# A change to a kernel

A Trainium2 kernel in raw Bass. Each change is traced through the code before it is run; then its result is given, and at the end why.

## The inputs

From the reference program:

~~~python
kernel_name = 'mk_rec_standalone_d1_rec_r8_c379e7'
_drawn_inputs = setup_inputs
def setup_inputs(seed: int=0):
    np.random.seed(seed)
    _w = jnp.asarray
    def _rec_inputs():
        import jax
        import jax.numpy as jnp
        _rk = jax.random.key(seed)
        r_x = -0.000292821 + 1.00034 * jax.random.normal(jax.random.fold_in(_rk, 1), (512, 64, 32), jnp.float32)
        return r_x
    r_x = _rec_inputs()
    def _L0_rec_setup():
        import jax, jax.numpy as jnp
        import numpy as np
        B, F, E = (256, 64, 32)
        H1, H2 = (64, 64)
        def _cin_layer(x0, hidden, W, b, n_fields, h_prev):
            Wr = W.reshape(W.shape[0], n_fields, h_prev)
            z = jnp.einsum('ofh,bef,beh->boe', Wr, x0, hidden) + b[:, None]
            return jax.nn.relu(z)
        key = jax.random.key(seed)
        k_x, k_w1, k_b1, k_w2, k_b2 = jax.random.split(key, 5)
        x = jax.random.normal(k_x, (B, F, E), dtype=jnp.float32)
        lim1 = float(np.sqrt(6.0 / (F * F + 2 * H1)))
        W1 = jax.random.uniform(k_w1, (2 * H1, F * F), jnp.float32, -lim1, lim1)
        b1 = jnp.zeros((2 * H1,), jnp.float32)
        lim2 = float(np.sqrt(6.0 / (F * H1 + H2)))
        W2 = jax.random.uniform(k_w2, (H2, F * H1), jnp.float32, -lim2, lim2)
        b2 = jnp.zeros((H2,), jnp.float32)
        return {'x': x, 'W1': W1, 'b1': b1, 'W2': W2, 'b2': b2}
    _L0_rec_all = _L0_rec_setup()
    _L0_rec_in = {k: v for k, v in _L0_rec_all.items() if k in ('W1', 'b1', 'W2', 'b2')}
    del _L0_rec_all
    return {'r_x': r_x, 'L0_rec_W1': _L0_rec_in['W1'], 'L0_rec_b1': _L0_rec_in['b1'], 'L0_rec_W2': _L0_rec_in['W2'], 'L0_rec_b2': _L0_rec_in['b2']}
def setup_inputs(seed=0):
    import zlib
    import numpy as np
    out = dict(_drawn_inputs(seed))
    spreads = {'L0_rec_b1': (0.0, 0.1), 'L0_rec_b2': (0.0, 0.1)}
    factors = {}
    for name, (base, spread) in spreads.items():
        noise = np.random.default_rng([zlib.crc32(name.encode()), seed]).standard_normal(out[name].shape)
        drawn = base * np.exp(spread * noise) if base else spread * noise
        out[name] = jnp.asarray(drawn.astype(out[name].dtype))
    for name, factor in factors.items():
        out[name] = (out[name] * factor).astype(out[name].dtype)
    return out
~~~

## The kernel

This version passes the check below.

~~~python
import concourse.bass as bass
from concourse import mybir
from contextlib import ExitStack
F = 64
O1, O2 = 128, 64
E = 32
W = 512
BT = W // E
NT = 8
NC1, NC2 = 2, 4
G = 4
NA = NC1 * NT // G
HG = NT // G
NB = (NC2 - 1) * HG
NP = HG
RING = 5
SLOTS = 3
LEAD = NA
STEP = NA + NB
AFTER_B = 4
def build(nc, turned, dup, w1, w1_swapped, w2, partner, b1, b2, out_direct, out_second):
    f32 = mybir.dt.float32
    ALU = mybir.AluOpType
    ACT = mybir.ActivationFunctionType
    AX = mybir.AxisListType
    tiles = turned.shape[0]
    LOOPS = (tiles - 2) // SLOTS
    assert 1 + SLOTS * LOOPS == tiles - 1 and STEP % RING == 0
    ctx = ExitStack()
    with ctx:
        def sb(name, shape):
            return ctx.enter_context(nc.sbuf_tensor(name, shape, f32))
        def pb(name, shape):
            return ctx.enter_context(nc.psum_tensor(name, shape, f32))
        def sem(name):
            return ctx.enter_context(nc.semaphore(name))
        R = sb("R", [128, SLOTS, NT, W])
        V = sb("V", [128, SLOTS, NC1, W])
        far = sb("far", [32, SLOTS, 2, W])
        w1_sb = sb("w1_sb", [128, NC1 * NT + 1, O1])
        w1_sw = sb("w1_sw", [128, NC1 * NT + 1, O1])
        w2_sb = sb("w2_sb", [128, NC2 * NT, O2])
        partner_sb = sb("partner_sb", [128, 1])
        b1_sb = sb("b1_sb", [O1, 1])
        b2_sb = sb("b2_sb", [2 * O2, 1])
        z = sb("z", [128, RING, G, W])
        zp = sb("zp", [128, NP, G, W])
        zs = sb("zs", [32, SLOTS, W])
        hid = sb("hid", [128, W])
        Hd = sb("Hd", [128, SLOTS, W])
        direct = sb("direct", [64, W])
        second = sb("second", [128, W // 2])
        sum_direct = sb("sum_direct", [64, tiles, BT])
        sum_second = sb("sum_second", [128, tiles, BT // 2])
        Vp = pb("Vp", [128, NC1, W])
        Hp = pb("Hp", [128, NC2 - 1, W])
        acc1 = pb("acc1", [O1, W])
        acc2 = pb("acc2", [2 * O2, W])
        w1_loaded = sem("w1_loaded")
        w2_loaded = sem("w2_loaded")
        w1_ready = sem("w1_ready")
        r_loaded = [sem(f"r_loaded{s}") for s in range(SLOTS)]
        v_loaded = [sem(f"v_loaded{s}") for s in range(SLOTS)]
        v_ready = sem("v_ready")
        h_ready = sem("h_ready")
        hid_ready = sem("hid_ready")
        hd_loaded = sem("hd_loaded")
        direct_ready = sem("direct_ready")
        second_ready = sem("second_ready")
        direct_summed = sem("direct_summed")
        second_summed = sem("second_summed")
        z_made = sem("z_made")
        z_used = sem("z_used")
        zp_made = sem("zp_made")
        zp_used = sem("zp_used")
        zs_made = sem("zs_made")
        stored = sem("stored")
        block = ctx.enter_context(nc.Block())
        def tile(n, k):
            return SLOTS * n + k
        def times(n, k, count, more=0):
            return n * (SLOTS * count) + (k * count + more)
        def is_first(n, k):
            return isinstance(n, int) and (n, k) == (0, 0)
        def rounds(n, k):
            return n + k // SLOTS + 1
        def ahead(n, k):
            return 0 if isinstance(n, int) and tile(n, k) == tiles - 1 else NA
        def a_group(n, k, a):
            return times(n, k - 1, STEP, LEAD + a)
        def b_group(n, k, b):
            return times(n, k, STEP, LEAD + ahead(n, k) + b)
        def steps(engine, step):
            step(0, 0)
            with engine.Fori(0, LOOPS) as n:
                for k in range(1, 1 + SLOTS):
                    step(n, k)
        @block.sync
        def _(sp):
            def addresses(n, k):
                at = (times(n, k, 160 * W), times(n, k, 160 * W, 32 * W), times(n, k, 156 * W))
                return at if isinstance(n, int) else tuple(sp.snap(v) for v in at)
            def load(n, k, at):
                s = k % SLOTS
                sp.dma_start(V[:, s, :, :],
                             bass.AP(tensor=dup.tensor, offset=at[0],
                                     ap=[[W, 128], [32 * W, NC1], [1, W]])).then_inc(v_loaded[s], 16)
                sp.dma_start(far[:, s, :, :],
                             bass.AP(tensor=dup.tensor, offset=at[1],
                                     ap=[[2 * W, 32], [64 * W, 2], [1, W]])).then_inc(v_loaded[s], 16)
                sp.dma_start(R[:, s, :, :],
                             bass.AP(tensor=turned.tensor, offset=at[2],
                                     ap=[[W, 128], [4 * W, NT], [1, W]])).then_inc(r_loaded[s], 16)
            def reload(n, k):
                at = addresses(n, k)
                sp.wait_ge(z_used, b_group(n, k - SLOTS, NB))
                load(n, k, at)
            sp.dma_start(w1_sb[:], w1).then_inc(w1_loaded, 16)
            sp.dma_start(w1_sw[:], w1_swapped).then_inc(w1_loaded, 16)
            sp.dma_start(b1_sb[:], b1).then_inc(w1_loaded, 16)
            sp.dma_start(partner_sb[:], partner).then_inc(w1_loaded, 16)
            load(0, 0, addresses(0, 0))
            load(0, 1, addresses(0, 1))
            sp.dma_start(w2_sb[:], w2).then_inc(w2_loaded, 16)
            sp.dma_start(b2_sb[:], b2).then_inc(w2_loaded, 16)
            load(0, 2, addresses(0, 2))
            loads = (tiles - SLOTS) // SLOTS
            with sp.Fori(1, 1 + loads) as n:
                for k in range(SLOTS):
                    reload(n, k)
            for k in range((tiles - SLOTS) % SLOTS):
                reload(1 + loads, k)
            sp.wait_ge(direct_summed, tiles)
            sp.dma_start(out_direct, sum_direct[:]).then_inc(stored, 16)
            sp.wait_ge(second_summed, tiles)
            sp.dma_start(out_second, sum_second[:]).then_inc(stored, 16)
            sp.wait_ge(stored, 32)
        @block.scalar
        def _(act):
            def copy_v(n, k):
                act.wait_ge(v_loaded[k % SLOTS], 32 * rounds(n, k))
                nc.scalar.activation(Vp[:], V[:, k % SLOTS, :, :], ACT.Copy).then_inc(v_ready, 1)
            def turn_h(n, k):
                act.wait_ge(hd_loaded, times(n, k + 1, 32))
                s = k % SLOTS
                for c in range(1, NC2):
                    size = 64 if c == 2 else 32
                    for q in range(0, 128, size):
                        to = (q + 32 * c) % 128
                        last = nc.scalar.activation(Hp[to:to + size, c - 1, :], Hd[q:q + size, s, :], ACT.Copy)
                last.then_inc(h_ready, 1)
            def take_z1(n, k, done):
                act.wait_ge(z_used, done)
                j = tile(n, k)
                act.wait_ge(hd_loaded, times(n, k, 32))
                nc.scalar.activation(hid[64:128, :], acc1[64:128, :], ACT.Relu,
                                     bias=b1_sb[64:128, :]).then_inc(hid_ready, 1)
                act.wait_ge(direct_summed, j)
                nc.scalar.activation(direct[:], acc1[0:64, :], ACT.Relu,
                                     bias=b1_sb[0:64, :]).then_inc(direct_ready, 1)
                act.wait_ge(hid_ready, j + 1)
                for r in range(2):
                    act.dma_start(Hd[r::2, k % SLOTS, :], hid[64:128, :]).then_inc(hd_loaded, 16)
            def take_z2(n, k):
                act.wait_ge(z_used, b_group(n, k, NB))
                nc.scalar.activation(second[:], acc2[:, 0:W // 2], ACT.Relu,
                                     bias=b2_sb[:]).then_inc(second_ready, 1)
            def step(n, k):
                act.wait_ge(z_made, LEAD if is_first(n, k) else a_group(n, k, NA))
                copy_v(n, k + 1)
                if not is_first(n, k):
                    act.wait_ge(z_made, b_group(n, k - 1, NB))
                turn_h(n, k)
                if not is_first(n, k):
                    take_z2(n, k - 1)
                take_z1(n, k + 1, a_group(n, k + 1, NA))
            act.wait_ge(w1_loaded, 64)
            copy_v(0, 0)
            take_z1(0, 0, LEAD)
            act.wait_ge(w2_loaded, 32)
            steps(act, step)
            n, k = LOOPS, 1
            act.wait_ge(z_made, b_group(n, k - 1, NB))
            turn_h(n, k)
            take_z2(n, k - 1)
            act.wait_ge(second_summed, tile(n, k))
            take_z2(n, k)
        @block.vector
        def _(dve):
            def products(group, ring, other, n, k, c, half):
                if not isinstance(group, int) or group >= RING:
                    dve.wait_ge(z_used, group - RING + 1)
                s = k % SLOTS
                nc.vector.tensor_tensor(
                    z[:, ring % RING, :, :], other.unsqueeze(1).to_broadcast([128, G, W]),
                    R[:, s, half * G:(half + 1) * G, :], ALU.mult).then_inc(z_made, 1)
            def layer1(n, k, first, ring):
                dve.wait_ge(r_loaded[k % SLOTS], 16 * rounds(n, k))
                dve.wait_ge(v_ready, tile(n, k) + 1)
                for a in range(NA):
                    products(first + a, ring + a, Vp[:, NC1 - 1 - a // HG, :], n, k, a // HG, a % HG)
            def sum_z1(n, k):
                j = tile(n, k)
                dve.wait_ge(direct_ready, j + 1)
                nc.vector.tensor_reduce(sum_direct[:, bass.ds(j, 1), :].rearrange("p o b -> p (o b)"),
                                        direct[:].rearrange("p (b e) -> p b e", e=E),
                                        AX.X, ALU.add).then_inc(direct_summed, 1)
            def sum_z2(n, k):
                j = tile(n, k)
                dve.wait_ge(second_ready, j + 1)
                nc.vector.tensor_reduce(sum_second[:, bass.ds(j, 1), :].rearrange("p o b -> p (o b)"),
                                        second[:].rearrange("p (b e) -> p b e", e=E),
                                        AX.X, ALU.add).then_inc(second_summed, 1)
            def layer2(n, k):
                dve.wait_ge(h_ready, tile(n, k) + 1)
                for b in range(NB):
                    if b == AFTER_B:
                        sum_z1(n, k)
                        if not is_first(n, k):
                            sum_z2(n, k - 1)
                    products(b_group(n, k, b), LEAD + ahead(n, k) + b, Hp[:, b // HG, :], n, k, 1 + b // HG, b % HG)
            def step(n, k):
                layer1(n, k + 1, a_group(n, k + 1, 0), LEAD)
                layer2(n, k)
            dve.wait_ge(w1_loaded, 64)
            nc.vector.tensor_tensor(w1_sb[:, 1:, :], w1_sb[:, 1:, :], w1_sw[:, 1:, :], ALU.add).then_inc(w1_ready, 1)
            nc.vector.scalar_tensor_tensor(out=w1_sb[:, 0, :], in0=w1_sw[:, 0, :], scalar=partner_sb[:, 0:1],
                                           in1=w1_sb[:, 0, :], op0=ALU.mult, op1=ALU.add).then_inc(w1_ready, 1)
            layer1(0, 0, 0, 0)
            steps(dve, step)
            n, k = LOOPS, 1
            layer2(n, k)
            sum_z2(n, k)
        @block.gpsimd
        def _(pool):
            def far_products(n, k):
                pool.wait_ge(v_loaded[k % SLOTS], 32 * rounds(n, k))
                s = k % SLOTS
                nc.gpsimd.tensor_tensor(zs[:, s, :], far[:, s, 0, :], far[:, s, 1, :],
                                        ALU.mult).then_inc(zs_made, 1)
            def layer2(n, k):
                s = k % SLOTS
                pool.wait_ge(r_loaded[s], 16 * rounds(n, k))
                pool.wait_ge(hd_loaded, times(n, k + 1, 32))
                for g in range(NP):
                    if not is_first(n, k):
                        pool.wait_ge(zp_used, times(n, k - 1, NP, g + 1))
                    nc.gpsimd.tensor_tensor(
                        zp[:, g, :, :], Hd[:, s, :].unsqueeze(1).to_broadcast([128, G, W]),
                        R[:, s, g * G:(g + 1) * G, :], ALU.mult).then_inc(zp_made, 1)
            def step(n, k):
                far_products(n, k + 1)
                layer2(n, k)
            far_products(0, 0)
            steps(pool, step)
            layer2(LOOPS, 1)
        @block.tensor
        def _(pe):
            def layer1(n, k, first, ring):
                j = tile(n, k)
                pe.wait_ge(zs_made, j + 1)
                if not is_first(n, k):
                    pe.wait_ge(direct_ready, j)
                nc.tensor.matmul(acc1[:], w1_sb[0:32, NC1 * NT, :], zs[:, k % SLOTS, :],
                                 start=True, stop=False)
                for a in range(NA):
                    pe.wait_ge(z_made, first + a + 1)
                    for g in range(G):
                        last = nc.tensor.matmul(acc1[:], w1_sb[:, a * G + g, :], z[:, (ring + a) % RING, g, :],
                                                start=False, stop=(a == NA - 1 and g == G - 1))
                    last.then_inc(z_used, 1)
            def contract2(kt, products, first, final):
                for half in range(2):
                    last = nc.tensor.matmul(acc2[half * O2:(half + 1) * O2, 0:W // 2], w2_sb[:, kt, :],
                                            products[:, half * (W // 2):(half + 1) * (W // 2)],
                                            start=first, stop=final)
                return last
            def layer2(n, k):
                if not is_first(n, k):
                    pe.wait_ge(second_ready, tile(n, k))
                for b in range(NB):
                    pe.wait_ge(z_made, b_group(n, k, b + 1))
                    for g in range(G):
                        last = contract2(NT + b * G + g, z[:, (LEAD + ahead(n, k) + b) % RING, g, :],
                                         b == 0 and g == 0, b == NB - 1 and g == G - 1)
                    last.then_inc(z_used, 1)
                    if b in (2, 4):
                        p = (b - 2) // 2
                        pe.wait_ge(zp_made, times(n, k, NP, p + 1))
                        for g in range(G):
                            last = contract2(p * G + g, zp[:, p, g, :], False, False)
                        last.then_inc(zp_used, 1)
            def step(n, k):
                layer1(n, k + 1, a_group(n, k + 1, 0), LEAD)
                layer2(n, k)
            pe.wait_ge(w1_ready, 2)
            layer1(0, 0, 0, 0)
            pe.wait_ge(w2_loaded, 32)
            steps(pe, step)
            layer2(LOOPS, 1)
def kernel(r_x, L0_rec_W1, L0_rec_b1, L0_rec_W2, L0_rec_b2):
    import numpy as np
    import concourse.bacc as bacc
    from concourse import mybir
    from concourse.bass_utils import run_bass_kernel_spmd as run
    x = np.asarray(r_x)
    tiles = x.shape[0] // BT
    xt = x.reshape(tiles, BT, F, E).transpose(0, 2, 1, 3).reshape(tiles, F, W)
    row = np.arange(128 + 4 * (NT - 1))
    turned = np.ascontiguousarray(xt[:, (row // 2 + row % 2) % F, :])
    dup = np.ascontiguousarray(xt[:, ((np.arange(160) - 32) // 2) % F, :])
    i, r = np.arange(128) // 2, np.arange(128) % 2
    t = np.arange(NT)
    f = (i[:, None] + 2 * t[None, :] + r[:, None]) % F
    h = (i[:, None] - 16 * np.arange(NC2)[None, :]) % F
    ff = np.broadcast_to(f[:, None, :], (128, NC2, NT)).reshape(128, NC2 * NT)
    hh = np.broadcast_to(h[:, :, None], (128, NC2, NT)).reshape(128, NC2 * NT)
    w2 = np.asarray(L0_rec_W2).reshape(O2, F, F)
    w2 = np.ascontiguousarray(w2[:, ff, hh].transpose(1, 2, 0))
    near = np.arange(128) % 32
    f1 = np.concatenate([ff[:, :NC1 * NT], near[:, None]], axis=1)
    h1 = np.concatenate([hh[:, :NC1 * NT], near[:, None] + 32], axis=1)
    w1 = np.asarray(L0_rec_W1).reshape(O1, F, F)
    w1a = np.ascontiguousarray(w1[:, f1, h1].transpose(1, 2, 0))
    w1b = np.ascontiguousarray(w1[:, h1, f1].transpose(1, 2, 0))
    arrays = {
        "turned": turned, "dup": dup, "w1": w1a, "w1_swapped": w1b, "w2": w2,
        "partner": (np.arange(128) % 2).astype(np.float32).reshape(128, 1),
        "b1": np.asarray(L0_rec_b1).reshape(O1, 1).copy(),
        "b2": np.tile(np.asarray(L0_rec_b2).reshape(O2, 1), (2, 1)),
    }
    nc = bacc.Bacc("TRN2", target_bir_lowering=False, num_devices=1)
    f32 = mybir.dt.float32
    args = [nc.dram_tensor(name, a.shape, f32, kind="ExternalInput").ap() for name, a in arrays.items()]
    out_direct = nc.dram_tensor("out_direct", (O2, tiles, BT), f32, kind="ExternalOutput").ap()
    out_second = nc.dram_tensor("out_second", (2 * O2, tiles, BT // 2), f32, kind="ExternalOutput").ap()
    build(nc, *args, out_direct, out_second)
    result = run(nc, [arrays], core_ids=[0]).results[0]
    direct = result["out_direct"].reshape(O2, tiles * BT)
    second = result["out_second"].reshape(2, O2, tiles, BT // 2).transpose(1, 2, 0, 3).reshape(O2, tiles * BT)
    return np.ascontiguousarray(np.concatenate([direct, second], axis=0).T)
~~~

## The check

Each version is built for the chip and then run in the instruction-level simulator with its race detector on. The run must end, and the outputs must be finite and agree with the reference within bounds. A version can fail by a data race, a semaphore race, a deadlock, NaN or inf, wrong values, a read of memory that it has not written, or a refusal by the build. The simulator fills memory that was never written with NaN and refuses most reads of bytes that still belong to an earlier tile. The race detector takes semaphore waits and drains, with what follows from them, as order. Queue order serves between TensorE's matmuls and transposes, except in the row-tile case below; on another engine it does not order a compute instruction's write after an earlier compute instruction's read, whatever the distance. It also counts as data races, when nothing orders them, two engines on one PSUM bank and 32-partition quadrant, reads included; two matmuls from different row tiles of one tiling mode into one bank and quadrant; and two Pool instructions in which different Q7 cores both read or both write the same 16 partitions, the cores being counted from each operand's start partition. A wait on an engine's compute instruction covers its earlier compute instructions. Most reads of SBUF or PSUM bytes last written under another tensor's name are refused, padding included.

## Change 1, to the kernel above

~~~diff
--- before.py
+++ after.py
@@ -8,44 +8,57 @@
 BT = W // E
 NT = 8
 NC1, NC2 = 2, 4
+K1 = NC1 * NT
+SLOTS = 3
+NS = 6
+PAIR = 2
+X_RING, H_RING, L_RING = 3, 6, 6
 G = 4
-NA = NC1 * NT // G
+KW = NS * PAIR
 HG = NT // G
 NB = (NC2 - 1) * HG
 NP = HG
-RING = 5
-SLOTS = 3
-LEAD = NA
-STEP = NA + NB
-AFTER_B = 4
+RING = 3
+STEP = 1 + NB
+PE_1 = [("h", 0), ("h", 1), ("w", 0), ("h", 2), ("l", 0), ("h", 3), ("l", 1), ("h", 4), ("l", 2), ("h", 5),
+        ("l", 3), ("l", 4), ("l", 5), ("far", 0)]
+PE_2 = [("b", 0), ("b", 1), ("p", 0), ("b", 2), ("b", 3), ("p", 1), ("b", 4), ("b", 5)]
+DVE_ORDER = [("x", 0), ("x", 1), ("x", 2), ("w", 0), ("x", 3), ("b", 0), ("x", 4), ("b", 1), ("x", 5), ("b", 2),
+             ("b", 3), ("sums", 0), ("b", 4), ("b", 5)]
 def build(nc, turned, dup, w1, w1_swapped, w2, partner, b1, b2, out_direct, out_second):
     f32 = mybir.dt.float32
+    f32r = mybir.dt.float32r
     ALU = mybir.AluOpType
     ACT = mybir.ActivationFunctionType
     AX = mybir.AxisListType
     tiles = turned.shape[0]
     LOOPS = (tiles - 2) // SLOTS
-    assert 1 + SLOTS * LOOPS == tiles - 1 and STEP % RING == 0
+    assert 1 + SLOTS * LOOPS == tiles - 1
+    assert SLOTS * STEP % RING == 0 and SLOTS * NS % X_RING == 0 and NS % H_RING == 0 and NS % L_RING == 0
     ctx = ExitStack()
     with ctx:
-        def sb(name, shape):
-            return ctx.enter_context(nc.sbuf_tensor(name, shape, f32))
+        def sb(name, shape, dtype=f32):
+            return ctx.enter_context(nc.sbuf_tensor(name, shape, dtype))
         def pb(name, shape):
             return ctx.enter_context(nc.psum_tensor(name, shape, f32))
         def sem(name):
             return ctx.enter_context(nc.semaphore(name))
         R = sb("R", [128, SLOTS, NT, W])
-        V = sb("V", [128, SLOTS, NC1, W])
-        far = sb("far", [32, SLOTS, 2, W])
-        w1_sb = sb("w1_sb", [128, NC1 * NT + 1, O1])
-        w1_sw = sb("w1_sw", [128, NC1 * NT + 1, O1])
+        V = sb("V", [128, NC1, W])
+        far = sb("far", [128, 2, W])
+        w1_hi = sb("w1_hi", [128, KW, O1], f32r)
+        w1_lo = sb("w1_lo", [128, KW, O1], f32r)
+        w1_whole = sb("w1_whole", [128, K1 + 1 - KW, O1])
         w2_sb = sb("w2_sb", [128, NC2 * NT, O2])
         partner_sb = sb("partner_sb", [128, 1])
         b1_sb = sb("b1_sb", [O1, 1])
         b2_sb = sb("b2_sb", [2 * O2, 1])
+        x1 = sb("x1", [128, X_RING, PAIR, W])
+        x1_hi = sb("x1_hi", [128, H_RING, PAIR, W], f32r)
+        x1_lo = sb("x1_lo", [128, L_RING, PAIR, W], f32r)
         z = sb("z", [128, RING, G, W])
         zp = sb("zp", [128, NP, G, W])
-        zs = sb("zs", [32, SLOTS, W])
+        zs = sb("zs", [128, W])
         hid = sb("hid", [128, W])
         Hd = sb("Hd", [128, SLOTS, W])
         direct = sb("direct", [64, W])
@@ -56,11 +69,17 @@
         Hp = pb("Hp", [128, NC2 - 1, W])
         acc1 = pb("acc1", [O1, W])
         acc2 = pb("acc2", [2 * O2, W])
+        z_flat = z[:].rearrange("p r g w -> p (r g w)")
+        w1_raw = z_flat[:, 0:(K1 + 1) * O1].rearrange("p (k o) -> p k o", o=O1)
+        w1_other = z_flat[:, (K1 + 1) * O1:2 * (K1 + 1) * O1].rearrange("p (k o) -> p k o", o=O1)
         w1_loaded = sem("w1_loaded")
         w2_loaded = sem("w2_loaded")
+        w1_summed = sem("w1_summed")
+        w1_rounded = sem("w1_rounded")
         w1_ready = sem("w1_ready")
         r_loaded = [sem(f"r_loaded{s}") for s in range(SLOTS)]
-        v_loaded = [sem(f"v_loaded{s}") for s in range(SLOTS)]
+        far_loaded = [sem(f"far_loaded{s}") for s in range(SLOTS)]
+        v_loaded = sem("v_loaded")
         v_ready = sem("v_ready")
         h_ready = sem("h_ready")
         hid_ready = sem("hid_ready")
@@ -71,25 +90,33 @@
         second_summed = sem("second_summed")
         z_made = sem("z_made")
         z_used = sem("z_used")
+        x_made = sem("x_made")
+        hi_made = sem("hi_made")
+        hi_used = sem("hi_used")
+        lo_made = sem("lo_made")
+        lo_used = sem("lo_used")
         zp_made = sem("zp_made")
         zp_used = sem("zp_used")
         zs_made = sem("zs_made")
+        z1_done = sem("z1_done")
         stored = sem("stored")
         block = ctx.enter_context(nc.Block())
-        def tile(n, k):
-            return SLOTS * n + k
         def times(n, k, count, more=0):
             return n * (SLOTS * count) + (k * count + more)
+        def tile(n, k):
+            return times(n, k, 1)
         def is_first(n, k):
             return isinstance(n, int) and (n, k) == (0, 0)
+        def is_last(n, k):
+            return isinstance(n, int) and tile(n, k) == tiles - 1
         def rounds(n, k):
             return n + k // SLOTS + 1
-        def ahead(n, k):
-            return 0 if isinstance(n, int) and tile(n, k) == tiles - 1 else NA
-        def a_group(n, k, a):
-            return times(n, k - 1, STEP, LEAD + a)
+        def w_group(n, k):
+            return 0 if is_first(n, k) else times(n, k, STEP, 1 - STEP)
         def b_group(n, k, b):
-            return times(n, k, STEP, LEAD + ahead(n, k) + b)
+            return times(n, k, STEP, (1 if is_last(n, k) else 2) + b)
+        def buffer(group, k, *more):
+            return group(0, k, *more) % RING
         def steps(engine, step):
             step(0, 0)
             with engine.Fori(0, LOOPS) as n:
@@ -97,33 +124,26 @@
                     step(n, k)
         @block.sync
         def _(sp):
-            def addresses(n, k):
-                at = (times(n, k, 160 * W), times(n, k, 160 * W, 32 * W), times(n, k, 156 * W))
-                return at if isinstance(n, int) else tuple(sp.snap(v) for v in at)
-            def load(n, k, at):
+            def load(n, k):
                 s = k % SLOTS
-                sp.dma_start(V[:, s, :, :],
-                             bass.AP(tensor=dup.tensor, offset=at[0],
-                                     ap=[[W, 128], [32 * W, NC1], [1, W]])).then_inc(v_loaded[s], 16)
-                sp.dma_start(far[:, s, :, :],
-                             bass.AP(tensor=dup.tensor, offset=at[1],
-                                     ap=[[2 * W, 32], [64 * W, 2], [1, W]])).then_inc(v_loaded[s], 16)
+                sp.dma_start(far[32 * s:32 * s + 32, :, :],
+                             bass.AP(tensor=dup.tensor, offset=times(n, k, 160 * W, 32 * W),
+                                     ap=[[2 * W, 32], [64 * W, 2], [1, W]])).then_inc(far_loaded[s], 16)
                 sp.dma_start(R[:, s, :, :],
-                             bass.AP(tensor=turned.tensor, offset=at[2],
+                             bass.AP(tensor=turned.tensor, offset=times(n, k, 156 * W),
                                      ap=[[W, 128], [4 * W, NT], [1, W]])).then_inc(r_loaded[s], 16)
             def reload(n, k):
-                at = addresses(n, k)
                 sp.wait_ge(z_used, b_group(n, k - SLOTS, NB))
-                load(n, k, at)
-            sp.dma_start(w1_sb[:], w1).then_inc(w1_loaded, 16)
-            sp.dma_start(w1_sw[:], w1_swapped).then_inc(w1_loaded, 16)
+                load(n, k)
+            sp.dma_start(w1_raw, w1).then_inc(w1_loaded, 16)
+            sp.dma_start(w1_other, w1_swapped).then_inc(w1_loaded, 16)
             sp.dma_start(b1_sb[:], b1).then_inc(w1_loaded, 16)
             sp.dma_start(partner_sb[:], partner).then_inc(w1_loaded, 16)
-            load(0, 0, addresses(0, 0))
-            load(0, 1, addresses(0, 1))
+            load(0, 0)
+            load(0, 1)
             sp.dma_start(w2_sb[:], w2).then_inc(w2_loaded, 16)
             sp.dma_start(b2_sb[:], b2).then_inc(w2_loaded, 16)
-            load(0, 2, addresses(0, 2))
+            load(0, 2)
             loads = (tiles - SLOTS) // SLOTS
             with sp.Fori(1, 1 + loads) as n:
                 for k in range(SLOTS):
@@ -137,28 +157,44 @@
             sp.wait_ge(stored, 32)
         @block.scalar
         def _(act):
+            def load_v(n, k):
+                if not is_first(n, k):
+                    act.wait_ge(v_ready, tile(n, k))
+                act.dma_start(V[:], bass.AP(tensor=dup.tensor, offset=times(n, k, 160 * W),
+                                            ap=[[W, 128], [32 * W, NC1], [1, W]])).then_inc(v_loaded, 16)
             def copy_v(n, k):
-                act.wait_ge(v_loaded[k % SLOTS], 32 * rounds(n, k))
-                nc.scalar.activation(Vp[:], V[:, k % SLOTS, :, :], ACT.Copy).then_inc(v_ready, 1)
-            def turn_h(n, k):
-                act.wait_ge(hd_loaded, times(n, k + 1, 32))
-                s = k % SLOTS
-                for c in range(1, NC2):
-                    size = 64 if c == 2 else 32
-                    for q in range(0, 128, size):
-                        to = (q + 32 * c) % 128
-                        last = nc.scalar.activation(Hp[to:to + size, c - 1, :], Hd[q:q + size, s, :], ACT.Copy)
+                act.wait_ge(v_loaded, times(n, k + 1, 16))
+                if not is_first(n, k):
+                    act.wait_ge(x_made, times(n, k, NS))
+                    act.wait_ge(z_made, 1 if isinstance(n, int) and k == 1 else times(n, k - 1, STEP, 2 - STEP))
+                nc.scalar.activation(Vp[:], V[:], ACT.Copy).then_inc(v_ready, 1)
+            def turn_h(n, k, c):
+                if c == 1:
+                    act.wait_ge(hd_loaded, times(n, k + 1, 32))
+                if not is_first(n, k):
+                    act.wait_ge(z_made, b_group(n, k - 1, c * HG))
+                size = 64 if c == 2 else 32
+                for q in range(0, 128, size):
+                    to = (q + 32 * c) % 128
+                    last = nc.scalar.activation(Hp[to:to + size, c - 1, :], Hd[q:q + size, k % SLOTS, :], ACT.Copy)
                 last.then_inc(h_ready, 1)
-            def take_z1(n, k, done):
-                act.wait_ge(z_used, done)
-                j = tile(n, k)
-                act.wait_ge(hd_loaded, times(n, k, 32))
+            def high_part(n, k, s):
+                act.wait_ge(x_made, times(n, k, NS, s + 1))
+                if not is_first(n, k):
+                    act.wait_ge(hi_used, times(n, k, NS, s + 1 - H_RING))
+                nc.scalar.activation(x1_hi[:, s % H_RING, :, :], x1[:, (k * NS + s) % X_RING, :, :],
+                                     ACT.Copy).then_inc(hi_made, 1)
+            def take_z1(n, k):
+                act.wait_ge(z1_done, tile(n, k + 1))
+                if not is_first(n, k):
+                    act.wait_ge(hd_loaded, times(n, k, 32))
                 nc.scalar.activation(hid[64:128, :], acc1[64:128, :], ACT.Relu,
                                      bias=b1_sb[64:128, :]).then_inc(hid_ready, 1)
-                act.wait_ge(direct_summed, j)
+                if not is_first(n, k):
+                    act.wait_ge(direct_summed, tile(n, k))
                 nc.scalar.activation(direct[:], acc1[0:64, :], ACT.Relu,
                                      bias=b1_sb[0:64, :]).then_inc(direct_ready, 1)
-                act.wait_ge(hid_ready, j + 1)
+                act.wait_ge(hid_ready, tile(n, k + 1))
                 for r in range(2):
                     act.dma_start(Hd[r::2, k % SLOTS, :], hid[64:128, :]).then_inc(hd_loaded, 16)
             def take_z2(n, k):
@@ -166,78 +202,119 @@
                 nc.scalar.activation(second[:], acc2[:, 0:W // 2], ACT.Relu,
                                      bias=b2_sb[:]).then_inc(second_ready, 1)
             def step(n, k):
-                act.wait_ge(z_made, LEAD if is_first(n, k) else a_group(n, k, NA))
+                load_v(n, k + 1)
+                turn_h(n, k, 1)
+                turn_h(n, k, 2)
                 copy_v(n, k + 1)
-                if not is_first(n, k):
-                    act.wait_ge(z_made, b_group(n, k - 1, NB))
-                turn_h(n, k)
-                if not is_first(n, k):
-                    take_z2(n, k - 1)
-                take_z1(n, k + 1, a_group(n, k + 1, NA))
-            act.wait_ge(w1_loaded, 64)
+                turn_h(n, k, 3)
+                for s in range(NS):
+                    high_part(n, k + 1, s)
+                    if s == 3 and not is_first(n, k):
+                        take_z2(n, k - 1)
+                take_z1(n, k + 1)
+            load_v(0, 0)
+            act.wait_ge(w1_summed, 1)
+            nc.scalar.activation(w1_hi[:], w1_raw[:, 0:KW, :], ACT.Copy).then_inc(w1_rounded, 1)
             copy_v(0, 0)
-            take_z1(0, 0, LEAD)
+            for s in range(NS):
+                high_part(0, 0, s)
+            take_z1(0, 0)
             act.wait_ge(w2_loaded, 32)
             steps(act, step)
             n, k = LOOPS, 1
-            act.wait_ge(z_made, b_group(n, k - 1, NB))
-            turn_h(n, k)
+            for c in range(1, NC2):
+                turn_h(n, k, c)
             take_z2(n, k - 1)
             act.wait_ge(second_summed, tile(n, k))
             take_z2(n, k)
         @block.vector
         def _(dve):
-            def products(group, ring, other, n, k, c, half):
-                if not isinstance(group, int) or group >= RING:
-                    dve.wait_ge(z_used, group - RING + 1)
-                s = k % SLOTS
-                nc.vector.tensor_tensor(
-                    z[:, ring % RING, :, :], other.unsqueeze(1).to_broadcast([128, G, W]),
-                    R[:, s, half * G:(half + 1) * G, :], ALU.mult).then_inc(z_made, 1)
-            def layer1(n, k, first, ring):
-                dve.wait_ge(r_loaded[k % SLOTS], 16 * rounds(n, k))
-                dve.wait_ge(v_ready, tile(n, k) + 1)
-                for a in range(NA):
-                    products(first + a, ring + a, Vp[:, NC1 - 1 - a // HG, :], n, k, a // HG, a % HG)
+            def v_copy(c, count):
+                return Vp[:, NC1 - 1 - c, :].unsqueeze(1).to_broadcast([128, count, W])
+            def split_products(n, k, s):
+                if s == 0:
+                    dve.wait_ge(v_ready, tile(n, k + 1))
+                    dve.wait_ge(r_loaded[k % SLOTS], 16 * rounds(n, k))
+                if not is_first(n, k) or s >= X_RING:
+                    dve.wait_ge(lo_made, times(n, k, NS, s + 1 - X_RING))
+                c, t = divmod(s * PAIR, NT)
+                nc.vector.tensor_tensor(x1[:, (k * NS + s) % X_RING, :, :], v_copy(c, PAIR),
+                                        R[:, k % SLOTS, t:t + PAIR, :], ALU.mult).then_inc(x_made, 1)
+            def whole_products(n, k):
+                if not is_first(n, k):
+                    free = w_group(n, k) - RING + 1
+                    if not isinstance(n, int) or free > 0:
+                        dve.wait_ge(z_used, free)
+                c, t = divmod(KW, NT)
+                nc.vector.tensor_tensor(z[:, buffer(w_group, k), :, :], v_copy(c, G),
+                                        R[:, k % SLOTS, t:t + G, :], ALU.mult).then_inc(z_made, 1)
+            def layer2_products(n, k, b):
+                c, half = divmod(b, HG)
+                if half == 0:
+                    dve.wait_ge(h_ready, times(n, k, NC2 - 1, c + 1))
+                if not is_first(n, k) or b_group(n, k, b) >= RING:
+                    dve.wait_ge(z_used, b_group(n, k, b) - RING + 1)
+                nc.vector.tensor_tensor(z[:, (b_group(0, k, b) - (1 if is_last(n, k) else 0)) % RING, :, :],
+                                        Hp[:, c, :].unsqueeze(1).to_broadcast([128, G, W]),
+                                        R[:, k % SLOTS, half * G:(half + 1) * G, :], ALU.mult).then_inc(z_made, 1)
             def sum_z1(n, k):
-                j = tile(n, k)
-                dve.wait_ge(direct_ready, j + 1)
-                nc.vector.tensor_reduce(sum_direct[:, bass.ds(j, 1), :].rearrange("p o b -> p (o b)"),
+                dve.wait_ge(direct_ready, tile(n, k + 1))
+                nc.vector.tensor_reduce(sum_direct[:, bass.ds(tile(n, k), 1), :].rearrange("p o b -> p (o b)"),
                                         direct[:].rearrange("p (b e) -> p b e", e=E),
                                         AX.X, ALU.add).then_inc(direct_summed, 1)
             def sum_z2(n, k):
-                j = tile(n, k)
-                dve.wait_ge(second_ready, j + 1)
-                nc.vector.tensor_reduce(sum_second[:, bass.ds(j, 1), :].rearrange("p o b -> p (o b)"),
+                dve.wait_ge(second_ready, tile(n, k + 1))
+                nc.vector.tensor_reduce(sum_second[:, bass.ds(tile(n, k), 1), :].rearrange("p o b -> p (o b)"),
                                         second[:].rearrange("p (b e) -> p b e", e=E),
                                         AX.X, ALU.add).then_inc(second_summed, 1)
-            def layer2(n, k):
-                dve.wait_ge(h_ready, tile(n, k) + 1)
-                for b in range(NB):
-                    if b == AFTER_B:
+            def step(n, k):
+                for what, number in DVE_ORDER:
+                    if what == "x" and not is_last(n, k):
+                        split_products(n, k + 1, number)
+                    if what == "w" and not is_last(n, k):
+                        whole_products(n, k + 1)
+                    if what == "b":
+                        layer2_products(n, k, number)
+                    if what == "sums":
                         sum_z1(n, k)
                         if not is_first(n, k):
                             sum_z2(n, k - 1)
-                    products(b_group(n, k, b), LEAD + ahead(n, k) + b, Hp[:, b // HG, :], n, k, 1 + b // HG, b % HG)
-            def step(n, k):
-                layer1(n, k + 1, a_group(n, k + 1, 0), LEAD)
-                layer2(n, k)
             dve.wait_ge(w1_loaded, 64)
-            nc.vector.tensor_tensor(w1_sb[:, 1:, :], w1_sb[:, 1:, :], w1_sw[:, 1:, :], ALU.add).then_inc(w1_ready, 1)
-            nc.vector.scalar_tensor_tensor(out=w1_sb[:, 0, :], in0=w1_sw[:, 0, :], scalar=partner_sb[:, 0:1],
-                                           in1=w1_sb[:, 0, :], op0=ALU.mult, op1=ALU.add).then_inc(w1_ready, 1)
-            layer1(0, 0, 0, 0)
+            nc.vector.scalar_tensor_tensor(out=w1_raw[:, 0, :], in0=w1_other[:, 0, :], scalar=partner_sb[:, 0:1],
+                                           in1=w1_raw[:, 0, :], op0=ALU.mult, op1=ALU.add)
+            nc.vector.tensor_tensor(w1_raw[:, 1:KW, :], w1_raw[:, 1:KW, :], w1_other[:, 1:KW, :],
+                                    ALU.add).then_inc(w1_summed, 1)
+            nc.vector.tensor_tensor(w1_whole[:], w1_raw[:, KW:, :], w1_other[:, KW:, :], ALU.add)
+            dve.wait_ge(w1_rounded, 1)
+            nc.vector.tensor_tensor(w1_lo[:], w1_raw[:, 0:KW, :], w1_hi[:].bitcast(f32),
+                                    ALU.subtract).then_inc(w1_ready, 1)
+            dve.wait_ge(w1_ready, 1)
+            for what, number in DVE_ORDER:
+                if what == "x":
+                    split_products(0, 0, number)
+                if what == "w":
+                    whole_products(0, 0)
             steps(dve, step)
-            n, k = LOOPS, 1
-            layer2(n, k)
-            sum_z2(n, k)
+            step(LOOPS, 1)
+            sum_z2(LOOPS, 1)
         @block.gpsimd
         def _(pool):
             def far_products(n, k):
-                pool.wait_ge(v_loaded[k % SLOTS], 32 * rounds(n, k))
                 s = k % SLOTS
-                nc.gpsimd.tensor_tensor(zs[:, s, :], far[:, s, 0, :], far[:, s, 1, :],
-                                        ALU.mult).then_inc(zs_made, 1)
+                pool.wait_ge(far_loaded[s], 16 * rounds(n, k))
+                if isinstance(n, int) and k == 1:
+                    pool.wait_ge(lo_made, NS)
+                elif not is_first(n, k):
+                    pool.wait_ge(zp_made, times(n, k - 1, NP))
+                q = slice(32 * s, 32 * s + 32)
+                nc.gpsimd.tensor_tensor(zs[q, :], far[q, 0, :], far[q, 1, :], ALU.mult).then_inc(zs_made, 1)
+                pool.wait_ge(zs_made, tile(n, k + 1))
+            def low_part(n, k, s):
+                pool.wait_ge(hi_made, times(n, k, NS, s + 1))
+                if not is_first(n, k):
+                    pool.wait_ge(lo_used, times(n, k, NS, s + 1 - L_RING))
+                nc.gpsimd.tensor_tensor(x1_lo[:, s % L_RING, :, :], x1[:, (k * NS + s) % X_RING, :, :],
+                                        x1_hi[:, s % H_RING, :, :].bitcast(f32), ALU.subtract).then_inc(lo_made, 1)
             def layer2(n, k):
                 s = k % SLOTS
                 pool.wait_ge(r_loaded[s], 16 * rounds(n, k))
@@ -248,27 +325,50 @@
                     nc.gpsimd.tensor_tensor(
                         zp[:, g, :, :], Hd[:, s, :].unsqueeze(1).to_broadcast([128, G, W]),
                         R[:, s, g * G:(g + 1) * G, :], ALU.mult).then_inc(zp_made, 1)
+            def layer1(n, k):
+                far_products(n, k)
+                for s in range(NS):
+                    low_part(n, k, s)
             def step(n, k):
-                far_products(n, k + 1)
+                layer1(n, k + 1)
                 layer2(n, k)
-            far_products(0, 0)
+            layer1(0, 0)
             steps(pool, step)
             layer2(LOOPS, 1)
         @block.tensor
         def _(pe):
-            def layer1(n, k, first, ring):
-                j = tile(n, k)
-                pe.wait_ge(zs_made, j + 1)
-                if not is_first(n, k):
-                    pe.wait_ge(direct_ready, j)
-                nc.tensor.matmul(acc1[:], w1_sb[0:32, NC1 * NT, :], zs[:, k % SLOTS, :],
-                                 start=True, stop=False)
-                for a in range(NA):
-                    pe.wait_ge(z_made, first + a + 1)
-                    for g in range(G):
-                        last = nc.tensor.matmul(acc1[:], w1_sb[:, a * G + g, :], z[:, (ring + a) % RING, g, :],
-                                                start=False, stop=(a == NA - 1 and g == G - 1))
-                    last.then_inc(z_used, 1)
+            def layer1(n, k):
+                if not is_first(n, k):
+                    pe.wait_ge(direct_ready, tile(n, k))
+                for at, (what, number) in enumerate(PE_1):
+                    first, final = at == 0, at == len(PE_1) - 1
+                    if what == "h":
+                        pe.wait_ge(hi_made, times(n, k, NS, number + 1))
+                        for g in range(PAIR):
+                            for w1_part in (w1_hi, w1_lo):
+                                last = nc.tensor.matmul(acc1[:], w1_part[:, number * PAIR + g, :],
+                                                        x1_hi[:, number % H_RING, g, :],
+                                                        start=first and g == 0 and w1_part is w1_hi, stop=False)
+                        last.then_inc(hi_used, 1)
+                    if what == "l":
+                        pe.wait_ge(lo_made, times(n, k, NS, number + 1))
+                        for g in range(PAIR):
+                            last = nc.tensor.matmul(acc1[:], w1_hi[:, number * PAIR + g, :],
+                                                    x1_lo[:, number % L_RING, g, :],
+                                                    start=False, stop=final and g == PAIR - 1)
+                        last.then_inc(lo_used, 1)
+                    if what == "w":
+                        pe.wait_ge(z_made, 1 if is_first(n, k) else times(n, k, STEP, 2 - STEP))
+                        for g in range(G):
+                            last = nc.tensor.matmul(acc1[:], w1_whole[:, g, :], z[:, buffer(w_group, k), g, :],
+                                                    start=False, stop=False)
+                        last.then_inc(z_used, 1)
+                    if what == "far":
+                        s = k % SLOTS
+                        q = slice(32 * s, 32 * s + 32)
+                        pe.wait_ge(zs_made, tile(n, k + 1))
+                        nc.tensor.matmul(acc1[:], w1_whole[q, G, :], zs[q, :], start=False, stop=final)\
+                          .then_inc(z1_done, 1)
             def contract2(kt, products, first, final):
                 for half in range(2):
                     last = nc.tensor.matmul(acc2[half * O2:(half + 1) * O2, 0:W // 2], w2_sb[:, kt, :],
@@ -278,23 +378,25 @@
             def layer2(n, k):
                 if not is_first(n, k):
                     pe.wait_ge(second_ready, tile(n, k))
-                for b in range(NB):
-                    pe.wait_ge(z_made, b_group(n, k, b + 1))
-                    for g in range(G):
-                        last = contract2(NT + b * G + g, z[:, (LEAD + ahead(n, k) + b) % RING, g, :],
-                                         b == 0 and g == 0, b == NB - 1 and g == G - 1)
-                    last.then_inc(z_used, 1)
-                    if b in (2, 4):
-                        p = (b - 2) // 2
-                        pe.wait_ge(zp_made, times(n, k, NP, p + 1))
+                for at, (what, number) in enumerate(PE_2):
+                    first, final = at == 0, at == len(PE_2) - 1
+                    if what == "b":
+                        pe.wait_ge(z_made, b_group(n, k, number + 1))
                         for g in range(G):
-                            last = contract2(p * G + g, zp[:, p, g, :], False, False)
+                            last = contract2(NT + number * G + g,
+                                             z[:, (b_group(0, k, number) - (1 if is_last(n, k) else 0)) % RING, g, :],
+                                             first and g == 0, final and g == G - 1)
+                        last.then_inc(z_used, 1)
+                    if what == "p":
+                        pe.wait_ge(zp_made, times(n, k, NP, number + 1))
+                        for g in range(G):
+                            last = contract2(number * G + g, zp[:, number, g, :], False, False)
                         last.then_inc(zp_used, 1)
             def step(n, k):
-                layer1(n, k + 1, a_group(n, k + 1, 0), LEAD)
+                layer1(n, k + 1)
                 layer2(n, k)
-            pe.wait_ge(w1_ready, 2)
-            layer1(0, 0, 0, 0)
+            pe.wait_ge(w1_ready, 1)
+            layer1(0, 0)
             pe.wait_ge(w2_loaded, 32)
             steps(pe, step)
             layer2(LOOPS, 1)
~~~

### Trace

1. The diff, in order.
- Constants: `RING` 5 to 3, `STEP` 7, `KW` 12, new order tables.
- Buffers: `V` has one slot; `far` and `zs` become partition blocks `32*s`. New are `w1_hi`, `w1_lo`, `x1_hi`, `x1_lo` (f32r), `x1` and `w1_whole`; raw weights sit inside `z`.
- Semaphores: `far_loaded[s]`, single `v_loaded`, `w1_summed`, `w1_rounded`, `x_made`, `hi_*`, `lo_*`, `z1_done`.
- Helpers: `w_group`, `b_group`, `buffer`.
- SP: no V load, no snaps. ACT: loads V, turns H bank by bank, makes high parts. DVE: interleaved order. Pool: low parts. PE: three split products per weight, far product last.

2. Space. With 32 tiles, bytes per partition: R 49152, V 4096, far 4096, w1 parts 6144+6144+2560, w2 8192, x1 12288, x1_hi and x1_lo 24576 each, z 24576, zp 16384, zs and hid 2048 each, Hd 6144, direct 2048, second 1024, sums 3072, small vectors 12. The total is 199180, under about 212,800. PSUM is unchanged: Vp 2, Hp 3, acc1 1, acc2 1 banks.

3. Weights inside `z`. `w1_raw` takes columns 0..2175 and `w1_other` 2176..4351 of 6144. Can `whole_products(0, 0)` overwrite them too early? ACT's read ends before `dve.wait_ge(w1_rounded, 1)`, and `dve.wait_ge(w1_ready, 1)` covers the `w1_lo` and `w1_whole` instructions. The subtract reads sums that DVE made itself; they are ordered through `w1_summed`, ACT, `w1_rounded`. The bytes keep the name `z`. ACT no longer waits on `w1_loaded`, but `w1_summed` follows DVE's wait for 64, so `b1_sb` is covered.

4. Weight indices. Split s=4 gives `divmod(8, 8)` = (1, 0), Vp bank 0, weights 8 and 9. The whole group gives `divmod(12, 8)` = (1, 4), weights 12..15 as `w1_whole[:, 0:4]`; index `G`=4 is raw column 16. That column uses `near = arange(128) % 32`, so every block at 32s holds the same far weights. Four products are expected, hi·hi, lo·hi and hi·lo are issued; the missing lo·lo is second-order small. Each f32r matmul has both operands f32r, and each f32 matmul both f32. Each f32r buffer is written by an instruction whose output is f32r, and its reads elsewhere are bitcast.

5. z group numbers. Tile 0 w is 0, tile 1 w is 1, b(0) is 2..7, w(2) is 8, b(1) is 9..14. A middle tile k has b at 7k+2..7k+7 and w(k+1) at 7k+1. At the end w(31)=211, b(30)=212..217, b(31)=218..223. DVE and PE both issue w(k+1) before b(k). The last buffer is (9-1+b)%3 = 2 for b=0, and 218%3 = 2. Twenty-one groups per trip keep the static slots in phase.

6. Reuse of z. w(2)=8 waits z_used 6, so group 5, also slot 2, is consumed. b(0) at 3 waits 1; at 4 waits 2. The initial waits that are skipped concern groups 0, 1 and 2 only. `reload` for tile 3 waits 8, all of b(0). PE waited for both zp groups before that, so Pool's reads of R are included, and of far by earlier Pool work.

7. Split rings. x1 slot s%3: product s waits `lo_made` 6k+s-2, after Pool read group s-3; Pool's wait on `hi_made` puts ACT's read before it too. x1_hi slot s: ACT waits `hi_used` 6k+s-5 for PE. Does Pool still read the previous tile's slot? ACT's `x_made` wait implies lo_made 6k+s-2, which exceeds 6(k-1)+s+1. x1_lo waits `lo_used` for the same distance of six. All three hold.

8. Vp, V, Hp. `load_v` waits v_ready k, so the old V has been read. `copy_v(k)` waits x_made 6k and z_made w(k-1)+1: for tile 1 that is 1, for tile 2 it is 2. `turn_h(k,c)` waits z_made b_group(k-1,2c): tile 1, c=1 waits 4, namely w0, w1, b0, b1. DVE waits h_ready 3k+c+1 before each bank. No Vp or Hp bank sees ACT and DVE together.

9. hid, direct, second, Hd. Skips apply to tile 0 only. take_z1(k) waits z1_done k+1, hd_loaded 32k and direct_summed k. Hd's three-slot reuse follows PE layer2(k-2), which waited for zp_made of the older tiles; ACT's own reads are covered by the hid_ready wait. take_z2(k-1) has no second_summed wait in the loop: what protects `second`? `high_part(k+1, 3)` waits for x3 of DVE step k, which follows sum_z2(k-2) in step k-1. At the tail, z_made b_group(30,6) covers sum_z2(29), and second_summed 31 covers the final one. PE waits second_ready and direct_ready before restarting acc2 and acc1.

10. Pool cores. `zs[q, :]` starting at 32 or 64 uses other cores on those partitions than the full instructions do. Before it, tile 1 waits lo_made 6, the last preceding Pool work; later tiles wait zp_made 2(k-1), again the last preceding. After it, `pool.wait_ge(zs_made, k+1)` precedes low parts. Rewriting zs for tile 3 waits zp_made 4; Pool's layer2(1) waited zp_used 2, which PE posts after far(0). Each direction is fenced.

11. Row tiles. The far matmul uses rows 32s into acc1 after 128-row matmuls, a different tiling mode. Far(k) and far(k+1), which are different 32-row tiles, are separated by z1_done, ACT, direct_ready. The 128-row matmuls overlap every row group, so queue order should stand; this is the least certain point. Start is set only on h0, g0, hi.

12. Deadlock. In step k DVE's x0 needs copy_v(k+1), which needs only step k-1 products and hd of tile k. x3 needs Pool low 0, after ACT high 0, with hi_used from layer1(k). b1(k) needs all b(k-1) consumed; zp(k-1) was made by Pool earlier. b2(k) needs w(k+1), after h0 and h1. b3(k) needs b0(k) consumed, so layer1(k+1) whole: x5 is already issued before it, ACT's take_z2(k-1) needs only old groups. sums(k) needs direct from take_z1(k), already reached. At the last step x and w are skipped and sum_z2(30) has take_z2(30) before ACT's final wait. No cycle.

13. Semaphores and addresses. Each reload of far or R follows consumption of the earlier count. v_loaded and hd_loaded reach their full multiples before the next tile's DMAs on them are issued. The unsnapped offsets are plain expressions of the loop register. `rounds` for k=4 gives n+2, correct.

14. Weighing: no fault found. The riskiest access is `zs[32*s...]` with its moving core mapping, closed by the `zp_made`/`lo_made` wait and `pool.wait_ge(zs_made, tile(n, k + 1))`. Residual risk lies in f32r rules and precision. The forecast is a pass.

Verdict before the run: it passes the check (chance of passing: 84 in 100).

### Result

The version passed the check.

## Why change 1 passed

A near version failed with a data race:

~~~text
RaceCondition: Serialization hazard (Pool instruction with Q7 core 2 reading SBUF partitions 32-47 then Pool instruction with Q7 core 0 reading SBUF partitions 32-47): the earlier instruction is Pool instruction #12 and engine Pool is only synchronized with Pool instructions through #9 when the current instruction issues; two Q7 cores both reading, or both writing, the same 16 SBUF partitions at the same time can corrupt data and hang the Pool engine (seen on trn2 hardware). Make the Pool engine wait for the earlier instruction's completion before it issues the current one.
Earlier instruction:
[cut]
~~~

From that version to this one:

~~~diff
--- before.py
+++ after.py
@@ -303,6 +303,11 @@
                 s = k % SLOTS
                 pool.wait_ge(far_loaded[s], 16 * rounds(n, k))
+                if isinstance(n, int) and k == 1:
+                    pool.wait_ge(lo_made, NS)
+                elif not is_first(n, k):
+                    pool.wait_ge(zp_made, times(n, k - 1, NP))
                 q = slice(32 * s, 32 * s + 32)
                 nc.gpsimd.tensor_tensor(zs[q, :], far[q, 0, :], far[q, 1, :], ALU.mult).then_inc(zs_made, 1)
+                pool.wait_ge(zs_made, tile(n, k + 1))
             def low_part(n, k, s):
                 pool.wait_ge(hi_made, times(n, k, NS, s + 1))
~~~

The place most easily broken is the new `zs[q, :]` block. The previous kernel kept every Pool operand at partition 0. Now `far[q, 0, :]` for tile 1 starts at partition 32, so core 0 reads 32-47, while full-width Pool instructions have core 2 there. The message states the deciding rule: two Q7 cores both reading, or both writing, the same 16 partitions need a wait for the earlier instruction's completion. The GPSIMD page agrees that consecutive Pool instructions are no barrier between cores.

The near version lacked the added waits. Its message gives core 2 and then core 0 reading 32-47, with Pool synchronized only through #9 when #12 mattered. The likely pair is a late `low_part` of tile 0 followed by the far product of tile 1; the printed message does not name them.

Here `pool.wait_ge(lo_made, NS)` waits for 6, covering all six low parts. Later tiles wait `zp_made` at 2(k-1), the last Pool instruction of `layer2` of tile k-2. In the other direction, `pool.wait_ge(zs_made, tile(n, k + 1))` holds the next full-width instruction. No run of a version with only one of the two fences is shown. The simulator pass does not settle behaviour on a chip.

The trace in hindsight. The forecast was right. Step 10 decided it: it saw that a start at 32 or 64 moves the cores, and it found both directions fenced with the right counts, 6 for tile 1 and 2(k-1) later. The recount confirms 199180 bytes, groups 211 and 218..223, and buffer 2 for the last tile's first group. Step 11 left row tiles open with "queue order should stand", and step 14 left f32r rules and precision open; the pass settles both for this check only. No step rested on left-out lines.

To carry over. When a change moves a Pool operand's start partition off that of its neighbours, recount the Q7 cores from the new start and look for a completion wait both before and after that instruction.
